# A change to a kernel

A Trainium2 kernel in raw Bass. Each change is traced through the code before it is run; then its result is given, and at the end why.

## The inputs

From the reference program:

~~~python
kernel_name = 'mk_gnn_ffn_d1_gnn_r16_8a17b1'
~~~

The reference program's inputs, by name, type and shape:

~~~text
x: float32 [6250, 256]
src: int32 [100000]
dst: int32 [100000]
L0_gnn_W_in: float32 [256, 256]
L0_gnn_b_in: float32 [256]
L0_gnn_Wl: float32 [4, 256, 256]
L0_gnn_bl: float32 [4, 256]
L0_gnn_Wg: float32 [4, 256, 256]
L0_gnn_bg: float32 [4, 256]
L0_gnn_gamma: float32 [4, 256]
L0_gnn_beta: float32 [4, 256]
L0_ffn_Wr: float32 [256, 8]
L0_ffn_br: float32 [8]
L0_ffn_W1: float32 [8, 256, 512]
L0_ffn_b1: float32 [8, 512]
L0_ffn_W2: float32 [8, 512, 256]
L0_ffn_b2: float32 [8, 256]
L0_ffn_gamma: float32 [256]
L0_ffn_beta: float32 [256]
~~~

## The kernel

This version passes the check below. Parts that the changes do not touch are left out, as marked.

~~~python
import concourse.bass as bass
from concourse import mybir
from contextlib import ExitStack
F32 = mybir.dt.float32
F16 = mybir.dt.float16
BF16 = mybir.dt.bfloat16
F8 = mybir.dt.float8e4
I32 = mybir.dt.int32
I16 = mybir.dt.int16
U32 = mybir.dt.uint32
U16 = mybir.dt.uint16
U8 = mybir.dt.uint8
# ... lines 13 to 15 left out
ds = bass.ds
P = 128
N = 6250
NE = 100000
D = 256
KC = D // P
T = -(-N // P)
# ... lines 23 to 38 stand in the diff
MG = 4
MLOOP = (T - 1) // (2 * MG)
# ... lines 41 to 43 left out
LAYERS = 4
SEVEN = 7
assert T % SEVEN == 0
EX, FF, TOP = 8, 512, 2
FC = FF // P
PADDST = (T + 1) * P - P // 2 + 8
EPS = 1e-5
SPAN = 30000.0
# ... lines 52 to 58 stand in the diff
def hold(eng, sem, value):
    eng.wait_ge(sem, value)
    eng.nop(nofuse=True)
class Steps:
    def __init__(self, eng, sem):
        self.eng, self.sem, self.base, self.k = eng, sem, 0, 0
    def at(self, base):
        self.base, self.k = base, 0
    def done(self, ins):
        ins.then_inc(self.sem, 1)
        self.k += 1
    def wait(self):
        self.eng.wait_ge(self.sem, self.base + self.k)
# ... lines 72 to 78 stand in the diff
    ctx = ExitStack()
    with ctx:
        def sb(name, shape, dt=F32):
# ... lines 82 to 95 stand in the diff
        def part(region, words, size):
            at[0] += words
            assert at[0] <= size
            return region[:, at[0] - words:at[0]]
        def scratch(words, place=None):
            return part(spare if place is None else place, words, T * D)
        raw_src = scratch(CH * P).bitcast(I32).rearrange("p (k e) -> p k e", e=P)
        raw_dst = scratch(CH * P).bitcast(I32).rearrange("p (k e) -> p k e", e=P)
        rawf = scratch(CH * P).rearrange("p (k e) -> p k e", e=P)
        src_int = scratch(COLS).bitcast(I32)
        part_int = scratch(COLS).bitcast(I32)
# ... lines 107 to 113 stand in the diff
        W2_s = scratch(TOP * FC * D, first).rearrange("p (a c f) -> p a c f", a=TOP, c=FC)
        SUPW = SUP * P
        gT = scratch(TOP * FC * SUPW, first).rearrange("p (f n) -> p f n", f=TOP * FC)
        xfT = scratch(KC * SUPW, first).rearrange("p (k n) -> p k n", k=KC)
        b2_s = scratch(TOP * D, first).rearrange("p (a f) -> p a f", a=TOP)
        b2c = scratch(D, first)
        dstf = sb("dstf", [P, COLS])
# ... lines 121 to 130 stand in the diff
        def work(*shape):
            words = 1
# ... lines 133 to 160 stand in the diff
        A32_s = Abuf.bitcast(I32).rearrange("p (a w) -> p a w", a=RING + 1)
        AG_s = Abuf.bitcast(BF16).rearrange("p (a m s) -> p a m s", m=T, s=P)
        U = work(RING * D).rearrange("p (a f) -> p a f", f=D)
        uT = work(D).bitcast(F16).rearrange("p (a k n) -> p a k n", k=KC, n=P)
# ... lines 165 to 174 left out
        xnb = sb("xnb", [P, D])
        xnT = sb("xnT", [P, KC, P])
        iota = sb("iota", [P, P], F16)
        rep = sb("rep", [P, P, WIN], F16)
        iota_w = sb("iota_w", [P, W], I16)
        ident = sb("ident", [P, P])
        mean_w = sb("mean_w", [P, P])
# ... lines 182 to 194 stand in the diff
        bet = sb("bet", [P, LAYERS, D])
        bad = sb("bad", [P, 1])
        flag = sb("flag", [1, 1], I32)
# ... lines 198 to 215 left out
        st = sb("st", [P, 6])
        mv = sb("mv", [P, 2])
# ... lines 218 to 230 stand in the diff
        ra = sb("ra", [1, 12, EX])
        rscal = sb("rscal", [1, 3, 4])
# ... lines 233 to 237 left out
        bank = [ctx.enter_context(nc.psum_tensor(f"bank{i}", [P, 512], F32)) for i in range(8)]
        T3 = [bank[i][:, 0:D].rearrange("p (k n) -> p k n", k=KC) for i in range(8)]
# ... lines 240 to 243 left out
        x0_in = sem("x0_in")
        x_in = sem("x_in")
        const_set = sem("const_set")
        pool_step = sem("pool_step")
        dve_setup = sem("dve_setup")
        raw_cast = sem("raw_cast")
# ... lines 250 to 252 left out
        hot_ready = sem("hot_ready")
        drel_ready = sem("drel_ready")
        hot_d_ready = sem("hot_d_ready")
        hot_used = sem("hot_used")
        words_ready = sem("words_ready")
        masks_ready = sem("masks_ready")
        staged = sem("staged")
        a_written = [sem(f"a_written{h}") for h in range(2)]
# ... lines 261 to 271 left out
        norms_done = sem("norms_done")
        sqrt_asked = sem("sqrt_asked")
# ... lines 274 to 281 stand in the diff
        xnT_done = sem("xnT_done")
        xnT_copied = sem("xnT_copied")
# ... lines 284 to 302 left out
        wl_in = sem("wl_in")
# ... lines 304 to 341 left out
        pool_ffn = sem("pool_ffn")
        frstd_ready = sem("frstd_ready")
# ... lines 344 to 350 stand in the diff
        OUT_PER = [16 * (LOOP + 1), 16 * LOOP, 16 * LOOP]
        def spans(f):
# ... lines 353 to 363 left out
        def columns_all(step):
            step(0, 0, 0)
            for i in range(MLOOP):
                for k in range(1, 2 * MG + 1):
                    step(i * (2 * MG) + k, k, i)
# ... lines 369 to 379 left out
        @block.sync
        def _(sp):
# ... lines 382 to 388 stand in the diff
            sp.wait_ge(raw_set, 1)
            for raw, v in ((raw_dst, dst), (raw_src, src)):
                sp.dma_start(raw[:, 0:CH - 1, :], v[0:full].rearrange("(k r e) -> r k e", r=P, e=P)).then_inc(edges_in, 16)
                sp.dma_start(raw[0:rest, CH - 1, :],
                             v[full:full + rest * P].rearrange("(r e) -> r e", e=P)).then_inc(edges_in, 16)
                sp.dma_start(raw[rest:rest + 1, CH - 1, 0:NE - full - rest * P],
                             v[full + rest * P:NE].rearrange("(r e) -> r e", r=1)).then_inc(edges_in, 16)
            sp.dma_start(Win_s[:], W_in.rearrange("(k p) f -> p k f", p=P)).then_inc(wts_in, 16)
            sp.dma_start(bin_s[:], b_in.rearrange("(o f) -> o f", o=1).to_broadcast([P, D])).then_inc(wts_in, 16)
            for s, v in ((gam, gamma), (bet, beta), (blg, bl), (bg_s, bg)):
                for l in range(LAYERS):
                    sp.dma_start(s[:, l, :], v[l:l + 1, :].to_broadcast([P, D])).then_inc(wts_in, 16)
            sp.dma_start(Wr_s[:], Wr.rearrange("(k p) e -> p k e", p=P)).then_inc(wts_in, 16)
            sp.dma_start(br_s[:], br.rearrange("(o e) -> o e", o=1)).then_inc(wts_in, 16)
# ... lines 403 to 424 stand in the diff
                    def load(n, t, i, a):
                        sp.wait_ge(agg_done, n + 1)
                        sp.dma_start(A32_s[:, a, :],
                                     A[ds(t, 1), :, :, :].rearrange("o p m s -> (o p) (m s)")).then_inc(a_in[a], 16)
# ... lines 429 to 455 left out
            for a, e in enumerate(chosen):
                sp.dma_start(W1_s[:, a * KC:(a + 1) * KC, :],
                             W1[ds(e, 1), :, :].rearrange("o (k p) f -> p (o k) f", p=P)).then_inc(w1_in, 16)
                sp.dma_start(b1_s[:, a, :], b1[ds(e, 1), :].rearrange("o (p c) -> (o p) c", c=FC)).then_inc(w1_in, 16)
            for a, e in enumerate(chosen):
                sp.dma_start(W2_s[:, a, :, :], W2[ds(e, 1), :, :].rearrange("o (p c) f -> p (o c) f", c=FC)).then_inc(w2_in, 16)
                sp.dma_start(b2_s[:, a, :], b2[ds(e, 1), :].to_broadcast([P, D])).then_inc(w2_in, 16)
            def store(t, i, u, r):
                sp.wait_ge(out_ready, t + SUP + 1)
                sp.dma_start(out[ds(t * P, r), :], xb[0:r, u, :]).then_inc(out_out[u], 16)
# ... lines 466 to 469 left out
        def _(pool):
# ... lines 471 to 474 left out
            pool.sem_inc(raw_set, 1)
# ... lines 476 to 479 left out
            pool.sem_inc(raw_set, 1)
            nc.gpsimd.affine_select(out=ident[:], in_=ident[:], compare_op=ALU.not_equal, fill=1.0, base=0,
                                    pattern=[[-1, P]], channel_multiplier=1).then_inc(const_set, 1)
            nc.gpsimd.affine_select(out=valid[:, T - 1:T], in_=valid[:, T - 1:T], compare_op=ALU.is_ge, fill=0.0,
                                    base=LAST - 1, pattern=[[0, 1]], channel_multiplier=-1).then_inc(const_set, 1)
            nc.gpsimd.iota(iota[:], pattern=[[1, P]], base=0, channel_multiplier=0,
# ... lines 486 to 492 stand in the diff
            nc.gpsimd.memset(mean_w[:], 1.0 / N).then_inc(const_set, 1)
# ... lines 494 to 499 stand in the diff
            pool.wait_ge(tab_ready, T)
            def again(t, i, u, r):
                hold(pool, x1_ready, t + 1)
                nc.gpsimd.dma_start(xb[0:r, u, :], x[ds(t * P, r), :]).then_inc(x2_in[u], 16)
            tiles3(pool, again)
            def rsqrt(t, i, u, r):
                hold(pool, fvar_ready, t + 1)
                nc.gpsimd.tensor_scalar(sd[0:r, :], mv[0:r, 1:2], EPS, 1.0, ALU.add, ALU.mult).then_inc(pool_ffn, 1)
# ... lines 508 to 511 left out
        def _(dve):
# ... lines 513 to 516 left out
            dve.sem_inc(u_ready, RING)
            dve.sem_inc(x1_ready, RING)
            dve.sem_inc(g_masked, 1)
            dve.sem_inc(out_ready, SUP)
# ... lines 521 to 527 stand in the diff
            for k in range(CH):
                own.wait()
                own.done(v.scalar_tensor_tensor(out=before[:], in0=tile_base[:], scalar=block_max[:, k:k + 1],
                                                in1=before[:], op0=ALU.is_gt, op1=ALU.add))
            own.wait()
            dve.sem_inc(before_set, 1)
            dve.wait_ge(edges_T, 1)
            own.done(v.tensor_copy(dstf[:, 0:512], bank[0][:, :]))
# ... lines 536 to 630 stand in the diff
                for s in range(4):
                    v.tensor_scalar(masked16[:, s, :], words16[:, a, :], 2 * s, 0x0303, ALU.logical_shift_right,
                                    ALU.bitwise_and).then_inc(masks_ready, 1)
            columns_all(hots)
            mask(T - 1, (T - 1) % 2)
            dve.wait_ge(masks_ready, 4 * T)
# ... lines 637 to 650 left out
            dve.wait_ge(deg_done, MG + 1 + T + 1)
            own.done(v.reduce_sum(bad[:], bank[6][:, 0:T], AX))
            own.wait()
            dve.sem_inc(bad_set, 1)
            dve.wait_ge(bad_sum, 1)
            v.tensor_scalar(flag[:], bank[4][0:1, 0:1], float(NE), None, ALU.not_equal).then_inc(flag_set, 1)
            def general():
                def word(n, m, g):
# ... lines 659 to 667 left out
                    dve.wait_ge(g_words, n + 2)
                    dve.wait_ge(g_staged, n + 1)
# ... lines 670 to 675 stand in the diff
            with dve.If(f == 1):
                general()
            v.tensor_scalar(degp[:], bank[6][:, 0:T], 1.0, None, ALU.add).then_inc(sqrt_asked, 1)
# ... lines 679 to 691 left out
            dve.sem_inc(scales_set, 1)
# ... lines 693 to 701 left out
            def low(n, to, h, at, made):
                dve.wait_ge(made, n + 1)
                v.scalar_tensor_tensor(out=tab[:, to, D:2 * D], in0=h, scalar=c_write[:, ds(at, 1)],
                                       in1=tab[:, to, 0:D], op0=ALU.mult, op1=ALU.subtract).then_inc(tab_ready, 1)
# ... lines 706 to 743 left out
            def moments(t):
                end_own.at(t * CE)
                hold(dve, x1_ready, t + RING + 1)
                end_own.done(v.bn_stats(st[:], H[:, t, :]))
                end_own.hold()
                end_own.done(v.bn_aggr(mv2[:], st[:]))
                end_own.wait()
                v.tensor_copy(mv_all[:, t, :], mv2[:]).then_inc(var2_ready, 1)
            def normal(t):
                end_own.at(t * CE + 2)
                dve.wait_ge(std2_ready, t + 1)
                end_own.done(v.reciprocal(rstd_all[:, ds(t, 1)], sd2[:]))
                end_own.wait()
                end_own.done(v.tensor_scalar(Zg, H[:, t, :], mv_all[:, t, 0:1], rstd_all[:, ds(t, 1)],
                                             ALU.subtract, ALU.mult))
                end_own.wait()
                add_rows(t, Zg).then_inc(xsum, 1)
# ... lines 761 to 856 left out
            def result(t, i, u, r):
# ... lines 858 to 879 left out
                dve.sem_inc(out_ready, 1)
# ... lines 881 to 890 left out
            dve.sem_inc(ew_ready, 1)
# ... lines 892 to 902 left out
        @block.scalar
        def _(act):
# ... lines 905 to 952 stand in the diff
                    for half in range(2):
                        ins = a.activation(gwords[:, half * HALF:(half + 1) * HALF], bank[half][:, 0:HALF], ACT.Copy)
# ... lines 955 to 966 left out
            a.activation(root[:], degp[:], ACT.Sqrt).then_inc(sqrt_done, 1)
# ... lines 968 to 975 stand in the diff
                    t = i * SEVEN + k
                    a.activation(tab[:, T + t, 0:D], X[:, t, :], ACT.Copy, scale=c_write[:, ds(t, 1)]).then_inc(hi0_ready, 1)
            act.wait_ge(wscale_set, 1)
            for l in range(LAYERS):
                a.activation(Wx[:, 0, l, :, :], Wl_s[:, l, :, :], ACT.Copy, scale=wscale[:, l:l + 1]).then_inc(whi_done, 1)
            act.wait_ge(wx_ready, 1)
            def spread(t):
                act.wait_ge(var2_ready, t + 1)
                a.activation(sd2[:], mv_all[:, t, 1:2], ACT.Sqrt, bias=eps_c[:]).then_inc(std2_ready, 1)
            def one(l, n0, last):
                there = (l & 1) * T
                act.wait_ge(mean_done, l + 1)
                a.activation(mean_s, T3[5], ACT.Copy).then_inc(mean_copied, 1)
                def step(n, t, i, s):
                    act.wait_ge(agg_done, n + RING + 1)
                    a.activation(lo_f[:, s, :], acc[s][:, D:2 * D], ACT.Copy).then_inc(lo_ready, 1)
                    act.wait_ge(uT_done, n + 1)
                    a.activation(uT[:, 0, :, :], T3[3], ACT.Copy).then_inc(uT_copied, 1)
# ... lines 994 to 996 left out
                    a.activation(sd[:], mv[:, 1:2], ACT.Sqrt, bias=eps_c[:]).then_inc(std_ready, 1)
# ... lines 998 to 1009 left out
            def xfT_tile(t, u, r):
                act.wait_ge(xfT_done, t + 1)
                a.activation(xfT[:, :, u * P:u * P + r], T3[3 + u % 2][:, :, 0:r], ACT.Copy).then_inc(xfT_copied, 1)
            def gelus(g0, w):
                for f in range(TOP * FC):
                    act.wait_ge(up_done, g0 + f + 1)
                    a.activation(gT[:, f, 0:w], bank[f % 3][:, 0:w], ACT.Gelu,
                                 bias=b1_s[:, f // FC, f % FC:f % FC + 1]).then_inc(gelu_done, 1)
# ... lines 1018 to 1028 left out
        def _(pe):
            mm = nc.tensor.matmul
            pe.sem_inc(g_used, WIN)
            pe.sem_inc(agg_done, RING)
            pe.sem_inc(g_deg, 1)
            pe.sem_inc(plane_used, 1)
            pe.sem_inc(deg_done, MG + 1)
            pe.wait_ge(const_set, CONSTS)
            for s in range(2):
                pe.wait_ge(raw_cast, s + 1)
                for k in range(CH):
                    ins = nc.tensor.transpose(bank[2 * s + k // 4][:, (k % 4) * P:(k % 4 + 1) * P], rawf[:, k, :], ident[:])
# ... lines 1041 to 1077 stand in the diff
                for k in range(KC):
                    ins = nc.tensor.transpose(T3[4][:, k, :], xnb[:, k * P:(k + 1) * P], ident[:])
                ins.then_inc(xnT_done, 1)
            def product(t):
                pe.wait_ge(xnT_copied, t + 1)
                mm(bank[7][:, 0:D], ones[0:1, :], bin_s[0:1, :], start=True, stop=False)
                for k in range(KC):
                    ins = mm(bank[7][:, 0:D], xnT[:, k, :], Win_s[:, k, :], start=False, stop=k == KC - 1)
                ins.then_inc(in_mm, 1)
# ... lines 1087 to 1093 left out
            columns_all(counts)
            turn(T - 1)
            pe.wait_ge(wsq_set, 1)
# ... lines 1097 to 1103 stand in the diff
            pe.wait_ge(bad_set, 1)
            mm(bank[4][:, 0:1], ones[:], bad[:], start=True, stop=True).then_inc(bad_sum, 1)
            def general():
# ... lines 1107 to 1223 left out
            def turn(t, u, r):
                pe.wait_ge(xf_ready, t + 1)
                if u >= 2:
                    pe.wait_ge(xfT_copied, t - 1)
                for k in range(KC):
                    ins = nc.tensor.transpose(T3[3 + u % 2][:, k, 0:r], U[0:r, u, k * P:(k + 1) * P], ident[0:r, 0:r])
                ins.then_inc(xfT_done, 1)
# ... lines 1231 to 1244 left out
            F8 = TOP * FC
# ... lines 1246 to 1285 left out
~~~

## The check

Each version is built for the chip and then run in the instruction-level simulator with its race detector on. The run must end, and the outputs must be finite and agree with the reference within bounds. A version can fail by a data race, a semaphore race, a deadlock, NaN or inf, wrong values, a read of memory that it has not written, or a refusal by the build. The simulator fills memory that was never written with NaN and refuses most reads of bytes that still belong to an earlier tile.

## Change 1, to the kernel above

~~~diff
--- before.py
+++ after.py
@@ -23,16 +23,21 @@
 LAST = N - (T - 1) * P
 NB = -(-NE // P)
 CH = -(-NB // P)
-WIN = 18
-STEP_LO, STEP_HI = 13, 17
-SLOTS = STEP_HI + WIN
-PAIRS = T // 2
-COLS = -(-NB // WIN) * WIN
+HALF_WIN = 10
+WIN = 2 * HALF_WIN
+HP = P // 2
+GROUP = 4
+GROUPS = -(-2 * T // GROUP)
+STEP_LO, STEP_HI = -2, 1
+STEP = HP * NE // (N * P)
+SLOTS = (GROUP - 1) * STEP + STEP_HI + HALF_WIN
+COLS = -(-(NB + SLOTS - HALF_WIN) // WIN) * WIN
 PK = 5
 LANES = 11
 PARTS = -(-P // LANES)
-WP = -(-T * LANES // 4) * 4
-HALFP = WP // 2
+TI = -(-T // 2)
+WP = TI * LANES
+WS = -(-WP // 4) * 4
 FIELDS = -(-T // PK)
 W = PK * P
 HALF = W // 2
@@ -52,7 +57,7 @@
 ROWNORM = 16.0
 CAPACITY = float(-(-N * 5 // (4 * EX)))
 DIV = -(-2048 // LANES)
-CONSTS = 12
+CONSTS = 14
 SUP = RING
 TURN_AT, PRODUCT_AT = 0, 8
 BEFORE_T, BEFORE_MM = 14, 24
@@ -72,7 +77,8 @@
     def hold(self):
         hold(self.eng, self.sem, self.base + self.k)
 def build(nc, x, src, dst, W_in, b_in, Wl, bl, Wg, bg, gamma, beta, Wr, br, W1, b1, W2, b2, fgamma, fbeta, out):
-    assert all(e * DIV >> 11 == e // LANES for e in range(P)) and 2 * PARTS <= 24 and 2 * PAIRS == T - 1
+    assert all(e * DIV >> 11 == e // LANES for e in range(P)) and 2 * PARTS <= 24 and PARTS == 12 and T % 2
+    assert GROUP * GROUPS == 4 * TI and COLS >= NB + SLOTS - HALF_WIN and COLS <= CH * P
     assert RING * LOOP == T - 1 and 2 * MG * MLOOP == T - 1 and NB <= 2 * 512 and FIELDS <= 10
     A = nc.dram_tensor("adjacency", [T, P, T, P // 4], I32).ap()
     AG = nc.dram_tensor("adjacency_general", [FIELDS * PK, PLANES, P, T, P], BF16).ap()
@@ -82,14 +88,14 @@
             return ctx.enter_context(nc.sbuf_tensor(name, shape, dt))
         def sem(name):
             return ctx.enter_context(nc.semaphore(name))
-        tab = sb("tab", [P, 2 * T, 2 * D], F16)
-        tabf = tab[:, :, :].rearrange("p t f -> p (t f)").bitcast(F32)
+        SW = 2 * TI * MG * P // 4
+        tabf = sb("tab", [P, T * D + 2 * SW])
+        tab = tabf[:, 0:2 * T * D].bitcast(F16).rearrange("p (t f) -> p t f", f=2 * D)
         X = tabf[:, 0:T * D].rearrange("p (t f) -> p t f", f=D)
-        H = tabf[:, T * D:].rearrange("p (t f) -> p t f", f=D)
+        H = tabf[:, T * D:2 * T * D].rearrange("p (t f) -> p t f", f=D)
         spare = tabf[:, T * D:]
-        stage = [spare[:, h * T * P:(h + 1) * T * P].bitcast(F8).rearrange("p (t m s) -> p t m s", m=MG, s=P)
-                 for h in range(2)]
-        stage32 = [spare[:, h * T * P:(h + 1) * T * P].bitcast(I32).rearrange("p (t m s) -> p t m s", m=MG, s=P // 4)
+        stage = [spare[:, h * SW:(h + 1) * SW].bitcast(F8).rearrange("p (q s) -> p q s", s=MG * P) for h in range(2)]
+        stage32 = [spare[:, h * SW:(h + 1) * SW].bitcast(I32).rearrange("p (q w) -> p q w", w=MG * P // 4)
                    for h in range(2)]
         gstage = spare[:, 0:PLANES * W // 2].bitcast(BF16).rearrange("p (k s) -> p k s", s=W)
         at = [0]
@@ -107,7 +113,10 @@
         field = scratch(COLS).bitcast(I32)
         lane = scratch(COLS).bitcast(I32)
         block_max = scratch(CH)
-        before = scratch(T)
+        before = scratch(GROUP * GROUPS)
+        startf = scratch(GROUP * GROUPS)[0:1, :]
+        stepf = scratch(GROUPS * (GROUP - 1))[0:1, :]
+        nominal = scratch(GROUPS * (GROUP - 1))[0:1, :]
         first = tabf[:, 0:T * D]
         at[0] = 0
         W1_s = scratch(TOP * KC * FF, first).rearrange("p (k f) -> p k f", f=FF)
@@ -121,10 +130,8 @@
         srcf = sb("srcf", [P, COLS])
         src_col = sb("src_col", [P, COLS])
         src_w = sb("src_w", [P, COLS])
-        starts = sb("starts", [1, T], I32)
-        startf = sb("startf", [1, T])
-        stepf = sb("stepf", [1, PAIRS])
-        steps = sb("steps", [1, PAIRS], I32)
+        starts = sb("starts", [1, GROUP * GROUPS], I32)
+        steps = sb("steps", [1, GROUPS * (GROUP - 1)], I32)
         RW = 11136
         region = sb("region", [P, RW])
         at[0] = 0
@@ -133,28 +140,19 @@
             for k in shape:
                 words *= k
             return part(region, words, RW)
-        hot_s = work(SLOTS * WP // 2).bitcast(BF16).rearrange("p (j s) -> p j s", s=WP)
-        hot_a = work(WIN * P // 2).bitcast(F16).rearrange("p (s j) -> p s j", j=WIN)
+        hot_s = work(SLOTS * WS // 2).bitcast(BF16).rearrange("p (j s) -> p j s", s=WS)
+        hot_d = [work(WIN * P // 2).bitcast(F16).rearrange("p (s j) -> p s j", j=WIN) for b in range(2)]
+        words_w = work(4 * WP)
+        words = words_w.bitcast(I32).rearrange("p (a s) -> p a s", a=2)
+        words16 = words_w.bitcast(U16).rearrange("p (a s) -> p a s", a=2)
+        masked_w = work(8 * WP)
+        masked8 = masked_w.bitcast(U8).rearrange("p (k q s b) -> p k q b s", k=4, s=LANES, b=4)
+        masked16 = masked_w.bitcast(U16).rearrange("p (k s) -> p k s", k=4)
         at[0] = 0
         ghot_s = work(WIN * W // 2).bitcast(BF16).rearrange("p (j s) -> p j s", s=W)
         ghot_d = work(WIN * P // 2).bitcast(F16).rearrange("p (s j) -> p s j", j=WIN)
         gwords = work(W).bitcast(I32)
         gmasked = work(PLANES * W).bitcast(I32).rearrange("p (k s) -> p k s", s=W)
-        LW = 2 * LAYERS * KC * D + 2 * D
-        later = sb("later", [P, LW])
-        Wx = later[:, 0:LAYERS * KC * D].bitcast(F16).rearrange("p (a l k f) -> p a l k f", a=2, l=LAYERS, k=KC)
-        Wg_s = later[:, LAYERS * KC * D:2 * LAYERS * KC * D].rearrange("p (k f) -> p k f", f=D)
-        hsum = later[:, LW - 2 * D:LW - D]
-        bias = later[:, LW - D:LW]
-        at[0] = 0
-        masked_w = part(later, 4 * WP, LW)
-        masked8 = masked_w.bitcast(U8).rearrange("p (k s b) -> p k s b", k=4, b=4)
-        masked16 = masked_w.bitcast(U16).rearrange("p (k s) -> p k s", k=4)
-        words_w = part(later, 2 * WP, LW)
-        words = words_w.bitcast(I32).rearrange("p (a s) -> p a s", a=2)
-        words16 = words_w.bitcast(U16).rearrange("p (a s) -> p a s", a=2)
-        hot_b = part(later, WIN * P // 2, LW).bitcast(F16).rearrange("p (s j) -> p s j", j=WIN)
-        hot_d = [hot_a, hot_b]
         at[0] = 0
         Abuf = work((RING + 1) * T * P // 4)
         A_s = Abuf.bitcast(F8).rearrange("p (a m s) -> p a m s", m=T, s=P)
@@ -182,13 +180,17 @@
         mean_last = sb("mean_last", [P, P])
         ones = sb("ones", [P, P])
         one_b = sb("one_b", [P, 1], BF16)
+        odd_i = sb("odd_i", [P, 2], I32)
+        odd_b = sb("odd_b", [P, 2], BF16)
         zero_b = sb("zero_b", [P, P], BF16)
-        tile_base = sb("tile_base", [P, T])
+        tile_base = sb("tile_base", [P, GROUP * GROUPS])
         group_base = sb("group_base", [P, FIELDS])
         valid = sb("valid", [P, T])
         eps_c = sb("eps_c", [P, 1])
         half_c = sb("half_c", [P, 1])
         Win_s = sb("Win_s", [P, KC, D])
+        Wx = sb("Wx", [P, 2, LAYERS, KC, D], F16)
+        Wg_s = sb("Wg_s", [P, LAYERS * KC, D])
         bin_s = sb("bin_s", [P, D])
         blg = sb("blg", [P, LAYERS, D])
         gam = sb("gam", [P, LAYERS, D])
@@ -218,13 +220,15 @@
         mv2 = sb("mv2", [P, 2])
         drel = [sb(f"drel{b}", [P, WIN], F16) for b in range(2)]
         xst = sb("xst", [P, 6])
-        xmv = sb("xmv", [P, 2])
-        xsd = sb("xsd", [P, 1])
-        xrs = sb("xrs", [P, 1])
-        xnb_bias = sb("xnb_bias", [P, 1])
+        xmv = sb("xmv", [P, 2, 2, 2])
+        xsd = sb("xsd", [P, 2])
+        xrs = sb("xrs", [P, 2, 2])
+        xnb_bias = sb("xnb_bias", [P, 2, 2])
         sd = sb("sd", [P, 1])
         rs = sb("rs", [P, 1])
         sd2 = sb("sd2", [P, 1])
+        hsum = sb("hsum", [P, D])
+        bias = sb("bias", [P, D])
         Wr_s = sb("Wr_s", [P, KC, EX])
         br_s = sb("br_s", [1, EX])
         mcol = sb("mcol", [P, KC])
@@ -274,8 +278,9 @@
         sqrt_done = sem("sqrt_done")
         wsq_set = sem("wsq_set")
         scales_set = sem("scales_set")
-        dve_x = sem("dve_x")
+        xst_ready = sem("xst_ready")
         xvar_ready = sem("xvar_ready")
+        xrs_ready = sem("xrs_ready")
         xstd_ready = sem("xstd_ready")
         xscale_ready = sem("xscale_ready")
         xn_ready = sem("xn_ready")
@@ -344,7 +349,7 @@
         out_ready = sem("out_ready")
         out_out = [sem(f"out_out{u}") for u in range(RING)]
         block = ctx.enter_context(nc.Block())
-        CX = 2
+        AW = 4 * 16
         CT = 9
         CE = 4
         CF = 8
@@ -382,7 +387,7 @@
             full = (CH - 1) * P * P
             rest = (NE - full) // P
             for h in range(2):
-                sp.sem_inc(a_written[h], 16)
+                sp.sem_inc(a_written[h], AW)
             for u in range(RING):
                 sp.sem_inc(out_out[u], 16)
             sp.sem_inc(g_written, 16 * PLANES)
@@ -403,22 +408,25 @@
             sp.dma_start(fgam[:], fgamma.rearrange("(o f) -> o f", o=1).to_broadcast([P, D])).then_inc(wts_in, 16)
             sp.dma_start(fbet[:], fbeta.rearrange("(o f) -> o f", o=1).to_broadcast([P, D])).then_inc(wts_in, 16)
             sp.wait_ge(raw_set, 2)
-            sp.dma_start(X[:, 0, :], x[0:P, :]).then_inc(x0_in, 16)
-            sp.dma_start(X[:, 1:T - 1, :], x[P:(T - 1) * P, :].rearrange("(t p) f -> p t f", p=P)).then_inc(x_in, 16)
+            sp.dma_start(X[:, 0:2, :], x[0:2 * P, :].rearrange("(t p) f -> p t f", p=P)).then_inc(x0_in, 16)
+            sp.dma_start(X[:, 2:T - 1, :], x[2 * P:(T - 1) * P, :].rearrange("(t p) f -> p t f", p=P)).then_inc(x_in, 16)
             sp.dma_start(X[0:LAST, T - 1, :], x[(T - 1) * P:N, :]).then_inc(x_in, 16)
             def write(h, m0, width):
                 sp.wait_ge(staged, m0 + width + 1)
-                sp.dma_start(A[:, :, ds(m0, width), :].rearrange("t p m s -> p t (m s)"),
-                             stage32[h][:, :, 0:width, :].rearrange("p t m s -> p t (m s)")).then_inc(a_written[h], 16)
+                for odd in range(2):
+                    n = TI - odd
+                    for e in range(2):
+                        sp.dma_start(A[odd::2, e * HP:(e + 1) * HP, ds(m0, width), :].rearrange("t p m s -> p t (m s)"),
+                                     stage32[h][odd::2, e * TI:e * TI + n, 0:width * P // 4]).then_inc(a_written[h], 16)
             with sp.Fori(0, MLOOP) as i:
                 for h in range(2):
                     write(h, i * (2 * MG) + h * MG, MG)
             write(0, T - 1, 1)
-            sp.wait_ge(a_written[0], 16 * (MLOOP + 2))
-            sp.wait_ge(a_written[1], 16 * (MLOOP + 1))
+            sp.wait_ge(a_written[0], AW * (MLOOP + 2))
+            sp.wait_ge(a_written[1], AW * (MLOOP + 1))
             def layer_weights():
                 sp.dma_start(Wl_s, Wl.rearrange("l (k p) f -> p l k f", p=P)).then_inc(wl_in, 16)
-                sp.dma_start(Wg_s, Wg.rearrange("l (k p) f -> p (l k) f", p=P)).then_inc(wl_in, 16)
+                sp.dma_start(Wg_s[:], Wg.rearrange("l (k p) f -> p (l k) f", p=P)).then_inc(wl_in, 16)
             def fast():
                 layer_weights()
                 def one(l, n0, last):
@@ -486,7 +494,7 @@
                            allow_small_or_imprecise_dtypes=True).then_inc(const_set, 1)
             nc.gpsimd.iota(iota_w[:], pattern=[[1, W]], base=0, channel_multiplier=0,
                            allow_small_or_imprecise_dtypes=True).then_inc(const_set, 1)
-            nc.gpsimd.iota(tile_base[:], pattern=[[P, T]], base=0, channel_multiplier=0,
+            nc.gpsimd.iota(tile_base[:], pattern=[[P, GROUP * GROUPS]], base=0, channel_multiplier=0,
                            allow_small_or_imprecise_dtypes=True).then_inc(const_set, 1)
             nc.gpsimd.iota(group_base[:], pattern=[[W, FIELDS]], base=0, channel_multiplier=0,
                            allow_small_or_imprecise_dtypes=True).then_inc(const_set, 1)
@@ -494,6 +502,9 @@
             nc.gpsimd.memset(ones[:], 1.0).then_inc(const_set, 1)
             nc.gpsimd.memset(one_b[:], 1.0).then_inc(const_set, 1)
             nc.gpsimd.memset(zero_b[:], 0.0).then_inc(const_set, 1)
+            nc.gpsimd.iota(odd_i[:], pattern=[[1, 2]], base=1, channel_multiplier=1).then_inc(const_set, 1)
+            nc.gpsimd.iota(nominal, pattern=[[0, GROUPS], [STEP, GROUP - 1]], base=STEP, channel_multiplier=0,
+                           allow_small_or_imprecise_dtypes=True).then_inc(const_set, 1)
             nc.gpsimd.memset(half_c[:], -0.5).then_inc(const_set, 1)
             nc.gpsimd.iota(rep[:], pattern=[[1, P], [0, WIN]], base=0, channel_multiplier=0,
                            allow_small_or_imprecise_dtypes=True).then_inc(const_set, 1)
@@ -521,7 +532,7 @@
             own.done(v.memset(eps_c[:], EPS))
             own.done(v.memset(before[:], 0.0))
             dve.wait_ge(edges_in, 96)
-            v.tensor_copy(rawf[:], raw_dst[:]).then_inc(raw_cast, 1)
+            v.tensor_scalar(rawf[:], raw_dst[:], 2.0, None, ALU.mult).then_inc(raw_cast, 1)
             dve.wait_ge(raw_cast, 1)
             own.done(v.reduce_max(block_max[:], rawf[:], AX))
             dve.wait_ge(const_set, CONSTS)
@@ -536,95 +547,129 @@
             own.done(v.tensor_copy(dstf[:, 512:COLS], bank[1][:, 0:COLS - 512]))
             v.tensor_copy(rawf[:], raw_src[:]).then_inc(raw_cast, 1)
             dve.wait_ge(starts_sum, 1)
-            even, odd = startf[0:1, 0:2 * PAIRS:2], startf[0:1, 1:2 * PAIRS:2]
-            own.done(v.tensor_scalar(startf[:], bank[4][0:1, 0:T], float(COLS - WIN), None, ALU.min))
-            own.wait()
-            own.done(v.tensor_scalar(even, even, float(COLS - SLOTS), None, ALU.min))
-            own.wait()
-            own.done(v.tensor_tensor(stepf[:], odd, even, ALU.subtract))
-            own.wait()
-            own.done(v.tensor_scalar(stepf[:], stepf[:], float(STEP_LO), float(STEP_HI), ALU.max, ALU.min))
-            own.wait()
-            own.done(v.tensor_copy(steps[:], stepf[:]))
-            own.done(v.tensor_tensor(odd, even, stepf[:], ALU.add))
-            own.wait()
-            own.done(v.tensor_copy(starts[:], startf[:]))
+            first = startf.rearrange("o (g i) -> o g i", i=GROUP)
+            step3 = stepf.rearrange("o (g i) -> o g i", i=GROUP - 1)
+            nominal3 = nominal.rearrange("o (g i) -> o g i", i=GROUP - 1)
+            base3 = first[:, :, 0:1].to_broadcast([1, GROUPS, GROUP - 1])
+            own.done(v.tensor_copy(startf, bank[4][0:1, 0:GROUP * GROUPS]))
+            own.wait()
+            own.done(v.tensor_tensor(step3, first[:, :, 1:GROUP], base3, ALU.subtract))
+            own.wait()
+            own.done(v.tensor_tensor(step3, step3, nominal3, ALU.subtract))
+            own.wait()
+            own.done(v.tensor_scalar(stepf, stepf, float(STEP_LO), float(STEP_HI), ALU.max, ALU.min))
+            own.wait()
+            own.done(v.tensor_tensor(step3, step3, nominal3, ALU.add))
+            own.wait()
+            own.done(v.tensor_copy(steps[:], stepf))
+            own.done(v.tensor_tensor(first[:, :, 1:GROUP], base3, step3, ALU.add))
+            own.wait()
+            own.done(v.tensor_copy(starts[:], startf))
             dve.wait_ge(edges_T, 2)
             own.done(v.tensor_copy(srcf[:, 0:512], bank[2][:, :]))
             own.done(v.tensor_copy(srcf[:, 512:COLS], bank[3][:, 0:COLS - 512]))
             own.done(v.tensor_copy(src_int[:, 0:512], bank[2][:, :]))
             own.done(v.tensor_copy(src_int[:, 512:COLS], bank[3][:, 0:COLS - 512]))
             own.wait()
-            own.done(v.tensor_scalar(part_int[:], src_int[:], 7, None, ALU.logical_shift_right))
+            own.done(v.tensor_scalar(part_int[:], src_int[:], 8, None, ALU.logical_shift_right))
             own.done(v.tensor_scalar(lane[:], src_int[:], P - 1, None, ALU.bitwise_and))
+            own.done(v.tensor_scalar(src_w[:].bitcast(I32), src_int[:], 7, 1, ALU.logical_shift_right, ALU.bitwise_and))
             own.wait()
             own.done(v.tensor_scalar(field[:], lane[:], DIV, None, ALU.mult))
-            own.done(v.scalar_tensor_tensor(out=src_w[:], in0=part_int[:], scalar=float(LANES - P), in1=srcf[:],
+            own.done(v.tensor_tensor(dstf[:], dstf[:], src_w[:].bitcast(I32), ALU.add))
+            own.wait()
+            own.done(v.tensor_scalar(field[:], field[:], 11, None, ALU.logical_shift_right))
+            own.wait()
+            own.done(v.tensor_tensor(part_int[:], part_int[:], field[:], ALU.subtract))
+            own.wait()
+            own.done(v.scalar_tensor_tensor(out=src_col[:], in0=part_int[:], scalar=float(LANES), in1=lane[:],
                                             op0=ALU.mult, op1=ALU.add))
-            own.wait()
-            own.done(v.tensor_scalar(lane[:], field[:], 11, None, ALU.logical_shift_right))
-            own.wait()
-            own.done(v.scalar_tensor_tensor(out=src_col[:], in0=lane[:], scalar=float(-LANES), in1=src_w[:],
-                                            op0=ALU.mult, op1=ALU.add))
-            own.done(v.tensor_scalar(field[:], lane[:], 2, 127, ALU.mult, ALU.add))
+            own.done(v.tensor_scalar(field[:], field[:], 2, 127, ALU.mult, ALU.add))
             own.wait()
             own.done(v.tensor_scalar(src_w[:].bitcast(I32), field[:], 23, None, ALU.logical_shift_left))
-            own.wait()
+            own.done(v.tensor_scalar(odd_i[:], odd_i[:], 1, None, ALU.bitwise_and))
+            own.wait()
+            own.done(v.tensor_copy(odd_b[:], odd_i[:]))
             dve.wait_ge(wts_in, WTS)
             own.done(v.tensor_tensor(blg[:], blg[:], bg_s[:], ALU.add))
             own.done(v.tensor_scalar(mean_last[:], mean_w[:], valid[:, T - 1:T], None, ALU.mult))
             own.wait()
-            x_own = Steps(dve, dve_x)
-            def freed(m, slot):
-                q = m // 2 - 1
-                return 2 * q * WIN + (slot + 1 if slot < STEP_LO else WIN + min(slot - STEP_LO, WIN - 1) + 1)
+            def freed(g, slot):
+                lows = [0] + [i * STEP + STEP_LO for i in range(1, GROUP)]
+                i = max(i for i in range(GROUP) if lows[i] <= slot)
+                return (g - 1) * GROUP * HALF_WIN + i * HALF_WIN + min(slot - lows[i], HALF_WIN - 1) + 1
             def relative(m):
-                start = dve.value_load(starts[0:1, m:m + 1], min_val=0, max_val=COLS - WIN)
-                v.tensor_scalar(drel[m % 2][:], dstf[:, ds(start, WIN)], tile_base[:, m:m + 1], None,
-                                ALU.subtract).then_inc(drel_ready, 1)
+                if m > 1:
+                    dve.wait_ge(hot_d_ready, m - 1)
+                for e in range(2):
+                    start = dve.value_load(starts[0:1, 2 * m + e:2 * m + e + 1], min_val=0, max_val=COLS - HALF_WIN)
+                    ins = v.tensor_scalar(drel[m % 2][:, e * HALF_WIN:(e + 1) * HALF_WIN], dstf[:, ds(start, HALF_WIN)],
+                                          tile_base[:, 2 * m + e:2 * m + e + 1], None, ALU.subtract)
+                ins.then_inc(drel_ready, 1)
             def hot_rows(m):
                 if m > 1:
                     dve.wait_ge(hot_used, (m - 1) * WIN)
                 dve.wait_ge(drel_ready, m + 1)
                 v.tensor_tensor(hot_d[m % 2], rep[:], drel[m % 2][:].unsqueeze(1).to_broadcast([P, P, WIN]),
                                 ALU.is_equal).then_inc(hot_d_ready, 1)
+            def spread(m):
+                dve.wait_ge(x_in if m > 1 else x0_in, 32 if m > 1 else 16)
+                if m:
+                    dve.wait_ge(xvar_ready, m)
+                if m >= 4:
+                    dve.wait_ge(xscale_ready, m // 2 - 1)
+                v.bn_stats(xst[:], X[:, m, :]).then_inc(xst_ready, 1)
+            def moments(m):
+                hold(dve, xst_ready, m + 1)
+                v.bn_aggr(xmv[:, m // 2 % 2, m % 2, :], xst[:]).then_inc(xvar_ready, 1)
+            def inverse(g):
+                n = min(2, T - 2 * g)
+                dve.wait_ge(xstd_ready, g + 1)
+                if g > 1:
+                    dve.wait_ge(xn_ready, 2 * g - 2)
+                v.reciprocal(xrs[:, g % 2, 0:n], xsd[:, 0:n]).then_inc(xrs_ready, 1)
+            def centre(g):
+                n = min(2, T - 2 * g)
+                dve.wait_ge(xrs_ready, g + 1)
+                v.scalar_tensor_tensor(out=xnb_bias[:, g % 2, 0:n], in0=xmv[:, g % 2, 0:n, 0], scalar=-1.0,
+                                       in1=xrs[:, g % 2, 0:n], op0=ALU.mult, op1=ALU.mult).then_inc(xscale_ready, 1)
             first_block = [None]
             def hots(m, k, i):
-                x_own.at(m * CX)
-                if m % 2 == 0:
-                    first_block[0] = dve.value_load(starts[0:1, m:m + 1], min_val=0,
-                                                    max_val=COLS - (SLOTS if m < T - 1 else WIN))
+                g, second = m // 2, m % 2
+                split = STEP + STEP_HI + HALF_WIN
+                if not second:
+                    first_block[0] = dve.value_load(starts[0:1, GROUP * g:GROUP * g + 1], min_val=0, max_val=NB)
                 if m == 0:
                     relative(0)
-                slots = range(WIN) if m % 2 == 0 else range(WIN, SLOTS)
-                for at, j in enumerate(slots):
-                    if m > 1:
-                        dve.wait_ge(hot_used, freed(m, j))
-                    v.tensor_scalar(hot_s[:, j, :], iota_w[:, 0:WP], src_col[:, ds(first_block[0] + j, 1)],
+                for at, j in enumerate(range(split, SLOTS) if second else range(split)):
+                    if g:
+                        dve.wait_ge(hot_used, freed(g, j))
+                    v.tensor_scalar(hot_s[:, j, :], iota_w[:, 0:WS], src_col[:, ds(first_block[0] + j, 1)],
                                     src_w[:, ds(first_block[0] + j, 1)], ALU.is_equal, ALU.mult).then_inc(hot_ready, 1)
                     if m == 0 and at == 0:
                         hot_rows(0)
-                    if at == 1:
-                        dve.wait_ge(x_in if k else x0_in, 32 if k else 16)
-                        x_own.done(v.bn_stats(xst[:], X[:, m, :]))
-                    if at == 2:
-                        x_own.hold()
-                        v.bn_aggr(xmv[:], xst[:]).then_inc(xvar_ready, 1)
-                    if k and at == 6:
+                    if m == 0 and at in (1, 3):
+                        spread(at // 2)
+                    if m == 0 and at in (2, 4):
+                        moments(at // 2 - 1)
+                    if m == 0 and at == 8:
+                        inverse(0)
+                    if m == 0 and at == 9:
+                        centre(0)
+                    if k and at == 3:
                         mask(m - 1, (k - 1) % 2)
+                    if m + 2 < T and at == (5 if m else 10):
+                        spread(m + 2)
+                    if m + 2 < T and at == (6 if m else 11):
+                        moments(m + 2)
                     if m < T - 1 and at == 9:
                         relative(m + 1)
-                    if at == 10:
-                        dve.wait_ge(xstd_ready, m + 1)
-                        if k:
-                            dve.wait_ge(xn_ready, m)
-                        x_own.done(v.reciprocal(xrs[:], xsd[:]))
-                    if at == 11:
-                        x_own.wait()
-                        v.tensor_scalar(xnb_bias[:], xmv[:, 0:1], xrs[:], -1.0, ALU.mult, ALU.mult).then_inc(xscale_ready, 1)
+                    if second and at == 11:
+                        inverse(g + 1)
                     if m < T - 1 and at == 12:
                         hot_rows(m + 1)
-                assert x_own.k == CX
+                    if second and at == 13:
+                        centre(g + 1)
             def mask(m, a):
                 dve.wait_ge(words_ready, m + 2)
                 dve.wait_ge(staged, m + 1)
@@ -670,6 +715,13 @@
                     for k in range(PLANES):
                         ins = v.tensor_scalar(gmasked[:, k, :], gwords, 0xFF << (8 * k), None, ALU.bitwise_and)
                     ins.then_inc(g_masked, 1)
+                own.done(v.tensor_copy(src_col[:].bitcast(I32), dstf[:]))
+                own.wait()
+                own.done(v.tensor_scalar(src_w[:].bitcast(I32), src_col[:].bitcast(I32), 1, None, ALU.logical_shift_right))
+                own.wait()
+                own.done(v.tensor_copy(dstf[:], src_w[:].bitcast(I32)))
+                own.wait()
+                own.base -= 3
                 every_word(dve, word)
                 dve.wait_ge(g_deg, T * FIELDS + 2)
             f = read_flag(dve)
@@ -905,48 +957,62 @@
             a = nc.scalar
             for s in (staged, words_ready, uT_copied, uT_split, g_words, g_staged):
                 act.sem_inc(s, 1)
-            def unpack(m, k, i):
+            def unpack(m, shifts):
+                k = (m - 1) % (2 * MG) + 1 if m else 0
+                i = (m - 1) // (2 * MG) if m else 0
                 h, slot = k // MG % 2, k % MG
-                if slot == 0:
-                    act.wait_ge(a_written[h], 16 * (i + k // (2 * MG) + 1))
+                if shifts[0] == 0 and slot == 0:
+                    act.wait_ge(a_written[h], AW * (i + k // (2 * MG) + 1))
                     act.wait_ge(deg_done, m + 1)
-                for f in sorted(range(PARTS), key=lambda f: f % 4):
-                    n = min(LANES, P - f * LANES)
-                    if f < 4:
-                        hold(act, masks_ready, m * 4 + f + 1)
-                    counts = masked8[:, f % 4, 0:T * LANES, f // 4].rearrange("p (t s) -> p t s", s=LANES)
-                    ins = a.activation(stage[h][:, :, slot, f * LANES:f * LANES + n], counts[:, :, 0:n], ACT.Copy,
+                for f in shifts:
+                    at = slot * P + f * LANES
+                    last = f == 3
+                    lift = 3 * LANES if slot == MG - 1 and not last else 0
+                    bytes_in = PARTS // 4 - last
+                    hold(act, masks_ready, m * 4 + f + 1)
+                    lanes = stage[h][:, :, at - lift:at - lift + bytes_in * 4 * LANES].rearrange("p q (b z) -> p q b z", b=bytes_in)
+                    ins = a.activation(lanes[:, :, :, lift:lift + LANES], masked8[:, f, :, 0:bytes_in, :], ACT.Copy,
                                        saturate=False)
-                ins.then_inc(staged, 1)
+                    if last:
+                        n = P - 11 * LANES
+                        ins = a.activation(stage[h][:, :, at + 8 * LANES:at + 8 * LANES + n], masked8[:, f, :, 2, 0:n],
+                                           ACT.Copy, saturate=False)
+                if last:
+                    ins.then_inc(staged, 1)
             def h0(t):
                 hold(act, in_mm, t + 1)
                 a.activation(X[:, t, :], bank[7][:, 0:D], ACT.Copy).then_inc(h0_ready, 1)
-            def extract(m, k, i):
-                act.wait_ge(xvar_ready, m + 1)
-                a.activation(xsd[:], xmv[:, 1:2], ACT.Sqrt, bias=eps_c[:]).then_inc(xstd_ready, 1)
-                if k:
-                    act.wait_ge(xnT_done, m)
-                    a.activation(xnT[:], T3[4], ACT.Copy).then_inc(xnT_copied, 1)
-                    unpack(m - 1, k - 1, i)
-                hold(act, xscale_ready, m + 1)
-                a.activation(xnb[:], X[:, m, :], ACT.Identity, scale=xrs[:], bias=xnb_bias[:]).then_inc(xn_ready, 1)
-                if k:
-                    h0(m - 1)
+            def root_of(g):
+                n = min(2, T - 2 * g)
+                act.wait_ge(xvar_ready, min(2 * g + 2, T))
+                a.activation(xsd[:, 0:n], xmv[:, g % 2, 0:n, 1], ACT.Sqrt, bias=eps_c[:]).then_inc(xstd_ready, 1)
+            def normal(m):
+                hold(act, xscale_ready, m // 2 + 1)
+                a.activation(xnb[:], X[:, m, :], ACT.Identity, scale=xrs[:, m // 2 % 2, m % 2:m % 2 + 1],
+                             bias=xnb_bias[:, m // 2 % 2, m % 2:m % 2 + 1]).then_inc(xn_ready, 1)
+            def extract(m):
                 act.wait_ge(hot_used, (m + 1) * WIN)
-                for half in range(2):
-                    ins = a.activation(words[:, k % 2, half * HALFP:(half + 1) * HALFP],
-                                       bank[k % 2 * 2 + half][:, 0:HALFP], ACT.Copy)
+                for e in range(2):
+                    ins = a.activation(words[:, m % 2, e * WP:(e + 1) * WP], bank[m % 2 * 2 + e][:, 0:WP], ACT.Copy)
                 ins.then_inc(words_ready, 1)
-            columns_all(extract)
-            unpack(T - 1, 2 * MG, MLOOP - 1)
-            act.wait_ge(xnT_done, T)
-            a.activation(xnT[:], T3[4], ACT.Copy).then_inc(xnT_copied, 1)
-            h0(T - 1)
+                act.wait_ge(xnT_done, m + 1)
+                a.activation(xnT[:], T3[4], ACT.Copy).then_inc(xnT_copied, 1)
+                if m % 2 == 0 and m + 2 < T:
+                    root_of(m // 2 + 1)
+                if m + 1 < T:
+                    normal(m + 1)
+                unpack(m, (0, 1))
+                h0(m)
+                unpack(m, (2, 3))
+            root_of(0)
+            normal(0)
+            for m in range(T):
+                extract(m)
             act.wait_ge(sqrt_asked, 1)
             a.activation(nstd[:], nmax[:, 0:1], ACT.Sqrt).then_inc(sqrt_done, 1)
             def general():
-                act.wait_ge(a_written[0], 16 * (MLOOP + 2))
-                act.wait_ge(a_written[1], 16 * (MLOOP + 1))
+                act.wait_ge(a_written[0], AW * (MLOOP + 2))
+                act.wait_ge(a_written[1], AW * (MLOOP + 1))
                 def word(n, m, g):
                     act.wait_ge(g_used, (n + 1) * COLS + WIN)
                     act.wait_ge(g_masked, n + 1)
@@ -968,8 +1034,8 @@
             def high(n, to, h, at, asked, done):
                 act.wait_ge(asked, n + 1)
                 a.activation(tab[:, to, 0:D], h, ACT.Copy, scale=c_write[:, ds(at, 1)]).then_inc(done, 1)
-            act.wait_ge(a_written[0], 16 * (MLOOP + 2))
-            act.wait_ge(a_written[1], 16 * (MLOOP + 1))
+            act.wait_ge(a_written[0], AW * (MLOOP + 2))
+            act.wait_ge(a_written[1], AW * (MLOOP + 1))
             act.wait_ge(scales_set, 1)
             with act.Fori(0, T // SEVEN) as i:
                 for k in range(SEVEN):
@@ -1041,37 +1107,43 @@
                 ins.then_inc(edges_T, 1)
                 if s == 0:
                     pe.wait_ge(before_set, 1)
-                    mm(bank[4][0:1, 0:T], ones[:, 0:1], before[:], start=True, stop=True).then_inc(starts_sum, 1)
+                    mm(bank[4][0:1, 0:GROUP * GROUPS], ones[:, 0:1], before[:], start=True, stop=True).then_inc(starts_sum, 1)
             pe.wait_ge(hot_ready, 1)
             def clear(start):
                 return mm(bank[6][:, 0:FIELDS * PK], zero_b[:], zero_b[:, 0:FIELDS * PK], start=start, stop=not start)
-            def degrees(m, k):
+            def degrees(m):
+                k = (m - 1) % (2 * MG) + 1 if m else 0
                 h, slot = k // MG % 2, k % MG
                 hold(pe, staged, m + 2)
-                for t in range(T):
-                    ins = mm(bank[6][:, t:t + 1], stage[h][:, t, slot, :], one_b[:], start=False, stop=False)
+                for q in range(2 * TI):
+                    i = q % TI
+                    ins = mm(bank[6][:, 2 * i:2 * i + 2], stage[h][:, q, slot * P:(slot + 1) * P], odd_b[:], start=False,
+                             stop=False)
                 ins.then_inc(deg_done, 1)
             def counts(m, k, i):
                 if k:
                     pe.wait_ge(words_ready, m)
-                block = 0
-                if m % 2:
-                    block = pe.value_load(steps[0:1, m // 2:m // 2 + 1], min_val=STEP_LO, max_val=STEP_HI)
-                ready = m // 2 * SLOTS + (STEP_HI if m % 2 else 0)
-                for j in range(WIN):
-                    if k and j == TURN_AT:
-                        turn(m - 1)
-                    if k and j == PRODUCT_AT:
-                        product(m - 1)
-                    if j == 0:
-                        pe.wait_ge(hot_d_ready, m + 1)
-                    pe.wait_ge(hot_ready, ready + j + 1)
-                    for half in range(2):
-                        ins = mm(bank[k % 2 * 2 + half][:, 0:HALFP], hot_d[m % 2][:, :, j],
-                                 hot_s[:, block + j, half * HALFP:(half + 1) * HALFP], start=j == 0, stop=j == WIN - 1)
-                    ins.then_inc(hot_used, 1)
+                for e in range(2):
+                    g, part = m // 2, m % 2 * 2 + e
+                    block = 0
+                    if part:
+                        at = g * (GROUP - 1) + part - 1
+                        block = pe.value_load(steps[0:1, at:at + 1], min_val=part * STEP + STEP_LO,
+                                              max_val=part * STEP + STEP_HI)
+                    ready = g * SLOTS + (part * STEP + STEP_HI if part else 0)
+                    for j in range(HALF_WIN):
+                        if k and e * HALF_WIN + j == TURN_AT:
+                            turn(m - 1)
+                        if k and e * HALF_WIN + j == PRODUCT_AT:
+                            product(m - 1)
+                        if e == 0 and j == 0:
+                            pe.wait_ge(hot_d_ready, m + 1)
+                        pe.wait_ge(hot_ready, ready + j + 1)
+                        mm(bank[k % 2 * 2 + e][:, 0:WP], hot_d[m % 2][:, :, e * HALF_WIN + j], hot_s[:, block + j, 0:WP],
+                           start=j == 0, stop=j == HALF_WIN - 1).then_inc(hot_used, 1)
+                if m > 1:
+                    degrees(m - 2)
                 if k:
-                    degrees(m - 1, k - 1)
                     add_mean(m - 1, mean_w)
             def turn(t):
                 pe.wait_ge(xn_ready, t + 1)
@@ -1097,7 +1169,8 @@
             for k in range(KC):
                 ins = mm(bank[2][:, 0:D], ones[:], Wsq[:, k, :], start=k == 0, stop=k == KC - 1)
             ins.then_inc(norms_done, 1)
-            degrees(T - 1, 2 * MG)
+            degrees(T - 2)
+            degrees(T - 1)
             product(T - 1)
             add_mean(T - 1, mean_last).then_inc(h0_summed, 1)
             clear(False).then_inc(deg_done, 1)
~~~

### Trace

1. The hunks in order.
   - Constants: HALF_WIN=10, WIN=20, GROUP=4, GROUPS=25, STEP=8, SLOTS=35, COLS=820, TI=25, WP=275, WS=276; CONSTS 12 to 14; new asserts.
   - `tab` becomes `tabf` with SW=6400 words per stage half. Scratch gains `startf`, `stepf`, `nominal`; `starts` and `steps` grow.
   - `hot_d`, `words_w` and `masked_w` move into `region`; `later` splits into `Wx`, `Wg_s`, `hsum`, `bias`.
   - New `odd_i`, `odd_b`; `xmv`, `xrs`, `xnb_bias` doubled; semaphores `xst_ready`, `xrs_ready`; AW=64.
   - SP: the first x load covers two tiles; A is written by four DMAs per step.
   - Pool: two more constants.
   - DVE: doubled destinations, steps per group, new source columns, `hots` split into 19 and 16 slots, statistics ahead by two tiles.
   - DVE `general`: `dstf` is halved again.
   - ACT: `unpack` in two parts around `h0`; new `extract` order.
   - PE: banks by half tile, `degrees` two tiles late, and a new tail.

2. Sizes. T=49, NB=782, CH=7. GROUP*GROUPS=100=4*TI. COLS must be at least 782+35-10=807, and 820 is, while CH*P=896. Scratch: 2688+3280+7+100+100+75+75=6325, below 12544. `tabf` has 12544+12800 words, so `2*T*D`=25088 fits. `region`: 4830+2560+1100+2200=10690, below 11136. SBUF: `tabf` grows by 1024 bytes, `rep` by 512, the four COLS arrays by 448; the split of `later` keeps 18432 bytes. The total cannot be formed, and the growth is small.

3. Does the address arithmetic hold? `dstf` becomes 2*dst plus bit 7 of src, so a half tile of 64 destinations spans 128 values, and `tile_base` is 128*(2m+e). PADDST=6344 doubles to 12688, past the last real window's end at 12544. The largest start is 781, and 781+34=815 is inside 820. `src_col` = (src>>8)*11 + lane%11, at most 274 for real edges. The weight exponent tops out at 127+22. These close. `odd_i` holds (1+p+c)&1, so column 0 selects even p, which matches even source tiles. The constants number 12+2=14.

4. Does `unpack` stay inside `stage`? Slot 3, f=2: at=406, lift=33, range 373 to 505 of 512, lanes from 406. Slot 3, f=3: 417 to 505 with two bytes, then 505 to 512 for the seven last lanes. In bounds. The four writes per step give 64=AW. At m=8, k=8, h=0 the ACT wait is 2*AW: the seed plus the first write. At m=48 it is 7*AW: the seed plus six loop writes. Closed.

5. Is a hot slot overwritten early? lows=[0,6,14,22]. Slot 18 takes i=2 and needs (g-1)*40+25 in `hot_used`; part 2 at its lowest block 14 reads it at j=4, the 25th matmul. Readiness: part 1 waits g*35+9+j+1, at most 19 slots, all from the first half of `hots`. The Trainium skill states that matmuls complete in program order, so the counter is a true bound.

6. Do the statistics wait in a circle? `hots(0)` runs moments 0 and 1 at 2 and 4; `root_of(0)` wants xvar_ready 2; `inverse(0)` follows at 8. Middle trip, hots(2g+1): spread and moments of 2g+3 at 5 and 6 release `root_of(g+1)` in extract(2g); `inverse(g+1)` waits for it at 11. extract(2g) needs turn(2g), issued at j=0 of counts(2g+1), before any hot wait. `spread(m)` waits `xscale_ready, m // 2 - 1`, which covers the previous use of that `xmv` slot. Closed.

7. A middle trip of the ACT/PE cycle, m=20. ACT runs words(20), the xnT copy after turn(20), `normal(21)`, `unpack(20,(0,1))`, `h0(20)`, then `unpack(20,(2,3))`. `h0(20)` holds for in_mm 21, that is product(20), which PE issues in counts(21) at j=8. mask(20) comes in hots(21) at 3. After its matmuls counts(21) issues `degrees(m - 2)`=degrees(19), which holds for staged 21: the seed 1 plus unpacks 0 to 19. That is already reachable, because product(19) ran in counts(20). The delay of two is what makes the split `unpack` safe here, since degrees(20) lies after product(20). Closed for the steady state.

8. Does the tail keep that order? counts(48) issues product(47), then degrees(46) and `add_mean(47)`. Afterwards PE runs turn(48), the norms, and then:
   `degrees(T - 2)`
   `degrees(T - 1)`
   `product(T - 1)`
   degrees(47) holds for staged 49; ACT finishes unpack(47) after `h0(47)`, and product(47) has run. It passes.
   degrees(48) executes `hold(pe, staged, m + 2)`, so staged 50. ACT seeds staged with 1, and `ins.then_inc(staged, 1)` fires only under `if last`, with f==3. Before extract(48) completes, staged is 1+48=49. The fiftieth increment comes from `unpack(48, (2, 3))`.
   In `extract(48)` ACT issues `unpack(m, (0, 1))`, then `h0(m)`, then `unpack(m, (2, 3))`. `h0(48)` executes `hold(act, in_mm, t + 1)`, so in_mm 49. The printed increment of in_mm is in `product`: one per tile, 48 for tiles 0 to 47. product(48) is the next instruction group on PE after degrees(48).

9. Could something else release either wait? PE's seeds before its constant wait are printed in full and do not include in_mm; ACT's seed loop lists staged once with 1. A hidden seed of in_mm would also let every earlier `h0(t)` read bank 7 before its product, so the printed count is consistent only with zero. mask(48) from DVE releases shifts 2 and 3, but ACT does not reach them while it sits in the hold of `h0(48)`. The queues are in order: ACT cannot start the later activations, and PE cannot pass its own hold to reach `product(48)`. The removed tail put all of `unpack(T - 1, ...)` before `h0(T - 1)`, so degrees(48) could go first; the new interleaving does not.

10. Remaining places. `words` slot m%2 is rewritten by extract(m) after unpack(m-2) consumed mask(m-2). Mask(m) waits staged m+1, so `masked16` is free. In `general`, `own.base -= 3` cancels the three added increments. `nominal` is written by an iota whose two-dimensional pattern has 75 elements, the size of its output; the Trainium skill does not say whether a flat output is accepted, and this is a minor build risk.

11. Weighing. The circle is degrees(48) waits for unpack(48,(2,3)), which follows h0(48), which waits for product(48), which follows degrees(48). It holds on every schedule, and the arithmetic before it closes. The `nominal` iota is only a possible build objection. The forecast is a deadlock at the last destination tile.

Verdict before the run: it deadlocks (chance of passing: 4 in 100).

### Result

The version deadlocked.

~~~text
DeadlockException: Deadlock detected!
simulate(): machine quiescent with 6 timeline(s) still parked — deadlock:
  Core 0: ACT waits for PE, PE waits for ACT.
  The program has branches, so an instruction said to be still to come may never run.
  Core 0: ACT is stuck at I-14800 (EventSemaphore, just before kernel.py:984): in_mm (Sem145) is 48 and must be >= 49. PE I-26787 (Matmult, kernel.py:1157) would add 1, but comes 53 instructions after I-26733, where PE is stuck.
  Core 0: PE is stuck at I-26733 (EventSemaphore, just before kernel.py:1120): staged (Sem118) is 49 and must be >= 50. ACT I-14808 (Activation, kernel.py:978) would add 1, but comes 6 instructions after I-14800, where ACT is stuck.
  Core 0: PL is stuck at I-445 (RegisterMove, just after kernel.py:509): tab_ready (Sem149) is 0 and must be >= 49. DVE I-12053 (TensorScalarPtr, kernel.py:756) would add 1, but comes 150 instructions after I-11671, where DVE is stuck; 10 more instructions would add to it.
  Core 0: DVE is stuck at I-11671 (TensorReduce, kernel.py:697): deg_done (Sem121) is 53 and must be >= 55. PE I-26783 (Matmult, kernel.py:1120) would add 1, but comes 50 instructions after I-26733, where PE is stuck; 1 more instruction would add to it.
  Core 0: SP is stuck at I-149 (DMACopy, kernel.py:419): staged (Sem118) is 49 and must be >= 50. ACT I-14808 (Activation, kernel.py:978) would add 1, but comes 6 instructions after I-14800, where ACT is stuck.
~~~

## Trying a fix

Steps 8 and 9 found this circle. The message matches: ACT holds in `h0(48)` with in_mm 48 of 49; PE holds in `degrees(48)` with staged 49 of 50. PL, DVE and SP only follow. PE must issue `product(T - 1)` before `degrees(T - 1)`.

~~~diff
--- before.py
+++ after.py
@@ -1171,6 +1171,6 @@
             ins.then_inc(norms_done, 1)
             degrees(T - 2)
+            product(T - 1)
             degrees(T - 1)
-            product(T - 1)
             add_mean(T - 1, mean_last).then_inc(h0_summed, 1)
             clear(False).then_inc(deg_done, 1)
~~~

`product(48)` needs xnT_copied 49, which ACT gives before `h0(48)`. It raises in_mm to 49, so `h0(48)` and `unpack(48, (2, 3))` run and staged reaches 50. That copy also follows `h0(47)`, so bank 7 is free; the degrees use bank 6. No count or space changes. The remaining risk is a wrong value or race in the layers, which the run never reached; it seems moderate, as the printed arithmetic closes. Chance of passing: 87 in 100.

The patched version passed the check.

The run confirms the cure: the program ends and its outputs agree with the reference; the patched version was not run on a chip. The swap adds no wait and gives up no part of the change. "PE must issue" is too strong: ACT could instead run `unpack(48, (2, 3))` before `h0(48)`, at the last tile only. That place would give up the split of `unpack` there, and no run tested it.

## Why change 1 failed

The rule is that on two in-order queues, the work that one engine awaits must be issued before any wait for what the other does after it. The circle comes from the order of `h0(m)` inside `extract` on ACT and from the unrolled tail on PE.

In the kernel before the change, all of `unpack(T - 1, ...)` preceded `h0(T - 1)`, so the same PE order was harmless.

A chip would hang too (not run): the Trainium skill makes ScalarE strict FIFO, keeps matmuls in program order and lists unsatisfiable semaphore waits as a hang cause.

The trace in hindsight. The forecast was right. Steps 8 and 9 decided it, and both hold. Step 7 had rightly cleared the steady state, where `degrees(20)` runs in counts(22), after `product(20)` in counts(21). Its reason is false: the delay of two is not what makes the split safe. With a delay of one, `degrees(20)` at the end of counts(21) would still follow `product(20)`, issued at j=8 of the same call. What protects the loop is that PE issues each product before the degrees of the same tile. Step 1 is loose: it calls `xmv`, `xrs` and `xnb_bias` doubled, but their printed shapes grow fourfold. Step 10's `own.base -= 3` fits only the path that skips the branch; where the branch is taken, the semaphore stays three ahead of the count.

Step 9 argued past lines left out: no printed line seeds `in_mm`, and the message's 48 settles that no hidden seed exists. Step 10's doubt, the two-dimensional pattern of the `nominal` iota, is settled for the build and simulator: the failing version reached the simulator, and the patched version passes with the same line. That settles nothing about the chip.

To carry over. When a change splits one engine's work around a wait on a second engine, recheck the unrolled tail of the second engine separately: the order that keeps the loop safe may be reversed there, so the awaited product must be issued before any wait on the work behind it.
